# Pool engine's recording of each batch's top experts: the key mask built in two instructions through a scratch tile

A Trainium2 kernel in raw Bass, reviewed for correctness before it was run.

## The reference

~~~python
import numpy as np
import jax
import jax.numpy as jnp
def _softmax(x, axis=-1):
    return jax.nn.softmax(x, axis=axis)
def _gelu(x):
    return jax.nn.gelu(x, approximate=True)
def _silu(x):
    return jax.nn.silu(x)
def _sigmoid(x):
    return jax.nn.sigmoid(x)
def _layernorm(x, axis=-1, eps=1e-05):
    m = jnp.mean(x, axis=axis, keepdims=True)
    v = jnp.var(x, axis=axis, keepdims=True)
    return (x - m) / jnp.sqrt(v + eps)
def _scatter_add(tgt, idx, src, axis=0):
    return tgt.at[idx].add(src)
def _segment_sum(src, seg, n):
    return jax.ops.segment_sum(src, seg, n)
kernel_name = 'mk_flamingo_gated_d1_seqx_r4_7540d6'
def setup_inputs(seed: int=0):
    np.random.seed(seed)
    _w = jnp.asarray
    def _rec_inputs():
        import jax
        import jax.numpy as jnp
        _rk = jax.random.key(seed)
        x = 7.22e-05 + 1 * jax.random.normal(jax.random.fold_in(_rk, 1), (64, 128, 512), jnp.float32)
        _lenS = 128 - jax.random.randint(jax.random.fold_in(_rk, 7), (64,), 0, max(1, 128 // 4) + 1, jnp.int32)
        _lenS2 = 128 - jax.random.randint(jax.random.fold_in(_rk, 8), (64,), 0, max(1, 128 // 4) + 1, jnp.int32)
        _ctx_512P = jax.random.normal(jax.random.fold_in(_rk, 11), (64, 16, 128), jnp.float32)
        _ctx_512c = jax.random.dirichlet(jax.random.fold_in(_rk, 511), 0.3 * jnp.ones((16,), jnp.float32), (64, 128))
        _ctx_512t = jnp.einsum('bsk,bkd->bsd', _ctx_512c, _ctx_512P)
        _ctx_512t = _ctx_512t * jax.lax.rsqrt(jnp.mean(jnp.square(_ctx_512t)) + 1e-12) * 0.953939
        ctx_512 = -0.000514642 + 1.00011 * (_ctx_512t + 0.3 * jax.random.normal(jax.random.fold_in(_rk, 611), (64, 128, 128), jnp.float32))
        _g = jax.random.normal(jax.random.fold_in(_rk, 9001), (2, 1), jnp.float32)
        _g = jnp.sign(_g) * jnp.maximum(jnp.abs(_g), 1.0) + (_g == 0) * 1.0
        g_xattn = _g[0]
        g_ffn = _g[1]
        return (x, ctx_512, g_xattn, g_ffn)
    x, ctx_512, g_xattn, g_ffn = _rec_inputs()
    def _L0_xattn_setup():
        import jax, jax.numpy as jnp
        import numpy as np
        import math
        NUM_Q_HEADS = 32
        NUM_KV_HEADS = 8
        key = jax.random.key(seed)
        k1, k2, k3 = jax.random.split(key, 3)
        B, S, E = (2, 512, 512)
        kv_E = NUM_KV_HEADS * (E // NUM_Q_HEADS)
        q = jax.random.normal(k1, (B, S, E), dtype=jnp.float32)
        k = jax.random.normal(k2, (B, S, kv_E), dtype=jnp.float32)
        v = jax.random.normal(k3, (B, S, kv_E), dtype=jnp.float32)
        return {'q': q, 'k': k, 'v': v}
    _L0_xattn_all = _L0_xattn_setup()
    _L0_xattn_in = {k: v for k, v in _L0_xattn_all.items() if k in ()}
    del _L0_xattn_all
    def _L0_ffn_setup():
        import jax, jax.numpy as jnp
        import numpy as np
        B, S, H = (1, 256, 512)
        E, K = (32, 4)
        F, FS = (352, 1408)
        CAP = 64
        def silu(x):
            return x * jax.nn.sigmoid(x)
        key = jax.random.key(seed)
        ks = jax.random.split(key, 9)
        sc = 0.02
        return {'hidden_states': jax.random.normal(ks[0], (B, S, H), jnp.float32), 'Wr': jax.random.normal(ks[1], (H, E), jnp.float32) * sc, 'Wg': jax.random.normal(ks[2], (E, H, F), jnp.float32) * sc, 'Wu': jax.random.normal(ks[3], (E, H, F), jnp.float32) * sc, 'Wd': jax.random.normal(ks[4], (E, F, H), jnp.float32) * sc, 'Wsg': jax.random.normal(ks[5], (H, FS), jnp.float32) * sc, 'Wsu': jax.random.normal(ks[6], (H, FS), jnp.float32) * sc, 'Wsd': jax.random.normal(ks[7], (FS, H), jnp.float32) * sc, 'Wse': jax.random.normal(ks[8], (H, 1), jnp.float32) * sc}
    _L0_ffn_all = _L0_ffn_setup()
    _L0_ffn_in = {k: v for k, v in _L0_ffn_all.items() if k in ('Wr', 'Wg', 'Wu', 'Wd', 'Wsg', 'Wsu', 'Wsd', 'Wse')}
    del _L0_ffn_all
    return {'x': x, 'ctx_512': ctx_512, 'g_xattn': g_xattn, 'g_ffn': g_ffn, 'L0_ffn_Wr': _L0_ffn_in['Wr'], 'L0_ffn_Wg': _L0_ffn_in['Wg'], 'L0_ffn_Wu': _L0_ffn_in['Wu'], 'L0_ffn_Wd': _L0_ffn_in['Wd'], 'L0_ffn_Wsg': _L0_ffn_in['Wsg'], 'L0_ffn_Wsu': _L0_ffn_in['Wsu'], 'L0_ffn_Wsd': _L0_ffn_in['Wsd'], 'L0_ffn_Wse': _L0_ffn_in['Wse']}
def reference(x, ctx_512, g_xattn, g_ffn, L0_ffn_Wr, L0_ffn_Wg, L0_ffn_Wu, L0_ffn_Wd, L0_ffn_Wsg, L0_ffn_Wsu, L0_ffn_Wsd, L0_ffn_Wse):
    import jax
    import jax.numpy as jnp
    def _L0_xattn_ref(q, k, v):
        import jax, jax.numpy as jnp
        import numpy as np
        import math
        NUM_Q_HEADS = 32
        NUM_KV_HEADS = 8
        B, S, E = q.shape
        H, KV = (NUM_Q_HEADS, NUM_KV_HEADS)
        D = E // H
        G = H // KV
        scale = math.sqrt(D)
        qh = q.reshape(B, S, KV, G, D).transpose(0, 2, 3, 1, 4)
        kh = k.reshape(B, S, KV, D).transpose(0, 2, 1, 3)
        vh = v.reshape(B, S, KV, D).transpose(0, 2, 1, 3)
        scores = jnp.einsum('bkgsd,bktd->bkgst', qh, kh) / scale
        weights = jax.nn.softmax(scores, axis=-1)
        out = jnp.einsum('bkgst,bktd->bkgsd', weights, vh)
        return out.transpose(0, 3, 1, 2, 4).reshape(B, S, E)
    def _L0_ffn_ref(hidden_states, Wr, Wg, Wu, Wd, Wsg, Wsu, Wsd, Wse):
        import jax, jax.numpy as jnp
        import numpy as np
        B, S, H = (1, 256, 512)
        E, K = (32, 4)
        F, FS = (352, 1408)
        CAP = 64
        def silu(x):
            return x * jax.nn.sigmoid(x)
        b, s_len, h = hidden_states.shape
        x = hidden_states.reshape(-1, h)
        T = x.shape[0]
        probs = jax.nn.softmax(x @ Wr, axis=-1)
        topw, topi = jax.lax.top_k(probs, K)
        topw = topw / jnp.sum(topw, axis=-1, keepdims=True)
        shared = silu(x @ Wsg) * (x @ Wsu) @ Wsd
        shared = shared * jax.nn.sigmoid(x @ Wse)
        sel = topi.reshape(-1)
        w = topw.reshape(-1)
        tok = jnp.repeat(jnp.arange(T), K)
        oh = jax.nn.one_hot(sel, E, dtype=jnp.int32)
        pos = (jnp.cumsum(oh, axis=0) * oh).sum(-1) - 1
        valid = (pos < CAP).astype(x.dtype)
        posc = jnp.clip(pos, 0, CAP - 1)
        xe = jnp.zeros((E, CAP, h), x.dtype).at[sel, posc].add(x[tok] * valid[:, None])
        g = silu(jnp.einsum('ech,ehf->ecf', xe, Wg))
        u = jnp.einsum('ech,ehf->ecf', xe, Wu)
        ye = jnp.einsum('ecf,efh->ech', g * u, Wd)
        y_pair = ye[sel, posc] * (w * valid)[:, None]
        out = shared.at[tok].add(y_pair)
        return out.reshape(b, s_len, h)
    x = x + jnp.tanh(g_xattn[0]) * _L0_xattn_ref(_layernorm(x, axis=-1), ctx_512, ctx_512)
    x = x + jnp.tanh(g_ffn[0]) * _L0_ffn_ref(_layernorm(x, axis=-1), L0_ffn_Wr, L0_ffn_Wg, L0_ffn_Wu, L0_ffn_Wd, L0_ffn_Wsg, L0_ffn_Wsu, L0_ffn_Wsd, L0_ffn_Wse)
    return x
_drawn_inputs = setup_inputs
def setup_inputs(seed=0):
    import zlib
    import numpy as np
    out = dict(_drawn_inputs(seed))
    spreads = {}
    factors = {'L0_ffn_Wr': 8.0,
     'L0_ffn_Wg': 8.0,
     'L0_ffn_Wu': 8.0,
     'L0_ffn_Wd': 8.0,
     'L0_ffn_Wse': 64.0,
     'L0_ffn_Wsg': 5.636,
     'L0_ffn_Wsu': 5.511,
     'L0_ffn_Wsd': 5.522}
    for name, (base, spread) in spreads.items():
        noise = np.random.default_rng([zlib.crc32(name.encode()), seed]).standard_normal(out[name].shape)
        drawn = base * np.exp(spread * noise) if base else spread * noise
        out[name] = jnp.asarray(drawn.astype(out[name].dtype))
    for name, factor in factors.items():
        out[name] = (out[name] * factor).astype(out[name].dtype)
    return out
~~~

## The kernel before

This version passed the check below.

Parts that the change does not touch are left out, as marked.

~~~python
import concourse.bass as bass
from concourse import mybir
from contextlib import ExitStack
F32 = mybir.dt.float32
F32R = mybir.dt.float32r
U32 = mybir.dt.uint32
I32 = mybir.dt.int32
ALU = mybir.AluOpType
ACT = mybir.ActivationFunctionType
AX = mybir.AxisListType
NB, S, E = 64, 128, 512
NH, NKV, D = 32, 8, 16
G = NH // NKV
KC = E // 128
TOK = NB * S
NE, TOPK, CAP = 32, 4, 64
FE, FS = 352, 1408
FC = FS // 128
NF = (5, 6)
EPS = 1e-5
FILLER, MARK = 3.0e38, 3.2e38
NC = 4
ROW = E + 2 * TOPK
TILE = 512
NT = TOK // TILE
TB = TILE // S
NPAIR = NE // 2
FEC = [(0, 128), (128, 128), (256, FE - 256)]
WA = 128 * NF[0]
WCH = WA // (NB // 2)
HT = TILE // 2
NW, NX = 7, 7
# ... lines 33 to 35 left out
ORDER = (B11, B21, T2, T1, T3, B22, T4)
def wait(eng, sem, value):
    if not isinstance(value, int) or value > 0:
        eng.wait_ge(sem, value)
def alone(eng, sem):
    eng.sem_inc(sem, 1)
class Count:
# ... lines 43 to 70 left out
def build(nc, x, ctx_in, g_xattn, g_ffn, Wr, Wg, Wu, Wd, Wsg, Wsu, Wsd, Wse, out):
    x_t = x
    out_rows = out.rearrange("b s e -> (b s) e")
    xn_dram = nc.dram_tensor("xn_rows", (TOK + 1, ROW), F32, kind="Internal").ap()
    xT_dram = nc.dram_tensor("xn_cols", (KC, 128, TOK), F32, kind="Internal").ap()
    stack = ExitStack()
    with stack:
        def maker(scope):
            def sb(name, shape, dt=F32):
                return scope.enter_context(nc.sbuf_tensor(name, shape, dt))
            def ps(name, shape, dt=F32):
                return scope.enter_context(nc.psum_tensor(name, shape, dt))
            def sem(name):
                return scope.enter_context(nc.semaphore(name))
# ... lines 85 to 91 left out
        gate_s = sb("gate_s", [128, NB])
        top = sb("top", [128, 2, NB * TOPK])
        top_val, top_idx = top[:, 0, :], top[:, 1, :]
        gate_z = sb("gate_z", [128, NB])
        WORK = TOK // 4
        chosen = sb("chosen", [128, NB, NE])
        rows = sb("rows", [128, TB, E])
        x_first = rows[:, :, :].rearrange("p j n -> p (j n)").rearrange("p (k t) -> p k t", k=KC)
        ws_h = sb("ws_h", [128, NW, 2, WA], F32R)
        def twice(sb, name, shape):
            with ExitStack() as first:
                raw = first.enter_context(nc.sbuf_tensor(name + "_raw", shape, F32))
            return raw, sb(name + "_l", shape, F32R)
        ws_raw, ws_l = twice(sb, "ws", [128, NW, 2, WA])
        with ExitStack() as scope:
            sb, ps, sem = maker(scope)
            xs = [sb(f"xs{i}", [128, E]) for i in range(2)]
            xres = [sb(f"xres{i}", [128, E]) for i in range(2)]
            kv = [sb(f"kv{i}", [128, NKV * D]) for i in range(2)]
            vals = [sb(f"vals{i}", [128, NKV, 32]) for i in range(2)]
            ks = sb("ks", [128, NKV, 64])
            qraw = [sb(f"qraw{i}", [128, E]) for i in range(2)]
            qs = [sb(f"qs{i}", [128, NC, G, 2, 64]) for i in range(2)]
            qt = [sb(f"qt{i}", [128, NC, G * 128], F32R) for i in range(2)]
            kt = [sb(f"kt{i}", [128, NC, 2 * 128], F32R) for i in range(2)]
            probs = [sb(f"probs{i}", [128, 2 * 512]) for i in range(4)]
            ot_sb = [sb(f"ot_sb{i}", [128, 512]) for i in range(2)]
            o_sb = sb("o_sb", [128, E])
            rec = sb("rec", [128, 16])
            x2 = [sb(f"x2_{i}", [128, E]) for i in range(2)]
            xn = [sb(f"xn_{i}", [128, E]) for i in range(2)]
            xnT = [sb(f"xnT{i}", [128, KC, 128]) for i in range(2)]
            wr = sb("wr", [128, KC, NE + 1])
            negmax = [sb(f"negmax{i}", [128, 16]) for i in range(2)]
            mt = [sb(f"mt{i}", [16, 128], F32R) for i in range(2)]
            st1, st2 = sb("st1", [128, 6]), sb("st2", [128, 6])
            mv1 = [sb(f"mv1_{i}", [128, 2]) for i in range(2)]
            mv2 = [sb(f"mv2_{i}", [128, 2]) for i in range(2)]
            ve1, rs1 = sb("ve1", [128, 1]), sb("rs1", [128, 1])
            ve2, rs2 = sb("ve2", [128, 1]), sb("rs2", [128, 1])
            mhalf = sb("mhalf", [128, 1])
            lg = [sb(f"lg{i}", [128, NE + 1 + TOPK]) for i in range(2)]
            marked = [sb(f"marked{i}", [128, NE + 1 + TOPK]) for i in range(2)]
            v8 = [sb(f"v8_{i}", [128, 8 + TOPK]) for i in range(2)]
            i8 = [sb(f"i8_{i}", [128, 8], U32) for i in range(2)]
            gx, gf = sb("gx", [128, 1]), sb("gf", [128, 1])
            key_of = sb("key_of", [128, NB])
            wst = sb("wst", [128, NW, 2, WCH])
            wst_cols = wst[:, :, :, :].rearrange("p c k n -> p (c k) n")
            p_max = ps("p_max", [128, 2, 512])
            p_exp = ps("p_exp", [128, 2, 512])
            p_tq = ps("p_tq", [128, 512])
            p_pv = ps("p_pv", [128, 512])
            p_ot = ps("p_ot", [128, 512])
            p_mt = ps("p_mt", [16, 128])
            x_in = [sem(f"x_in{i}") for i in range(2)]
            kv_in = [sem(f"kv_in{i}") for i in range(2)]
            xres_in = [sem(f"xres_in{i}") for i in range(2)]
            v_in = [sem(f"v_in{i}") for i in range(2)]
            mrow_in = [sem(f"mrow_in{i}") for i in range(2)]
            x2_out = [sem(f"x2_out{i}") for i in range(2)]
            xn_out = [sem(f"xn_out{i}") for i in range(2)]
            xnT_out = [sem(f"xnT_out{i}") for i in range(2)]
            wr_in, g_in = sem("wr_in"), sem("g_in")
            spare_d, spare_p, spare_s = sem("spare_d"), sem("spare_p"), sem("spare_s")
            consts, tanh_done = sem("consts"), sem("tanh_done")
            pads, id0 = sem("pads"), sem("id0")
            wst_in, wsum_done, whi_done, wlo_done, x_first_in = sem("wst_in"), sem("wst_sums"), sem("whi_done"), sem("wlo_done"), sem("x_first_in")
            rs1_done, rs2_done, qraw_done = sem("rs1_done"), sem("rs2_done"), sem("qraw_done")
            top_done, kept, fillers = sem("top_done"), sem("kept"), sem("fillers")
            stat1, stat2 = sem("stat1"), sem("stat2")
            ks_done, qs_done, xn_done = sem("ks_done"), sem("qs_done"), sem("xn_done")
            pool_chain, dve_chain = sem("pool_chain"), sem("dve_chain")
            tq_mm, k_mm, p1_mm, p2_mm = sem("tq_mm"), sem("k_mm"), sem("p1_mm"), sem("p2_mm")
            pv_mm, ot_mm, mt_mm = sem("pv_mm"), sem("ot_mm"), sem("mt_mm")
            xnT_mm, lg_mm = sem("xnT_mm"), sem("lg_mm")
            max_done, exp_done, tq_done = sem("max_done"), sem("exp_done"), sem("tq_done")
            kt_done, pv_done, mt_done = sem("kt_done"), sem("pv_done"), sem("mt_done")
            ot_done, x2_done, xnT_done, lg_done = sem("ot_done"), sem("x2_done"), sem("xnT_done"), sem("lg_done")
            FIRST, LAST = 7, 61
            def iterations(eng, body, count=None):
                for b in range(FIRST):
                    body(Batch((b - 1) // 2, b - 2 * ((b - 1) // 2)))
                start = count.at if count else 0
                with eng.Fori((FIRST - 1) // 2, (LAST - 1) // 2) as pair:
                    if count:
                        count.turn = (pair - (FIRST - 1) // 2) * count.per_turn
                    body(Batch(pair, 1))
                    body(Batch(pair, 2))
                if count:
                    assert count.at - start == count.per_turn, count.at - start
# ... lines 183 to 190 left out
            def w_cols(tensor, pair):
                return tensor[:, :, :, :].rearrange("p c k n -> p (c k) n")[:, :, bass.ts(pair, WCH)]
            block = scope.enter_context(nc.Block())
            @block.sync
            def _(sp):
                sp.dma_start(wr[:, :, 0:NE], Wr.rearrange("(k p) e -> p k e", p=128)).then_inc(wr_in, 16)
                sp.dma_start(wr[:, :, NE:NE + 1], Wse.rearrange("(k p) e -> p k e", p=128),
                             allow_slow_non_contiguous=True).then_inc(wr_in, 16)
                sp.dma_start(gx[:, :], g_xattn.rearrange("(a n) -> a n", a=1).to_broadcast([128, 1])).then_inc(g_in, 16)
                sp.dma_start(gf[:, :], g_ffn.rearrange("(a n) -> a n", a=1).to_broadcast([128, 1])).then_inc(g_in, 16)
                def load_in(b):
                    wait(sp, qraw_done, b.n - 1)
# ... lines 203 to 205 left out
                def body(B):
# ... lines 207 to 210 left out
                    for c in range(NC):
# ... lines 212 to 216 left out
                        if c == 0:
# ... lines 218 to 220 left out
                            if (B - 3).ok:
                                b = B - 3
                                wait(sp, xn_done, b.n + 1)
                                sp.dma_start(xn_dram[bass.ts(b.n, 128), 0:E], xn[b.par][:, :]).then_inc(xn_out[b.par], 16)
                        if c == 1:
                            if B.ok:
# ... lines 227 to 230 left out
                            if (B - 3).ok:
                                b = B - 3
                                wait(sp, xnT_done, b.n + 1)
                                alone(sp, spare_s)
                                sp.dma_start(xT_dram[:, :, bass.ts(b.n, 128)].rearrange("k p t -> p k t"), xnT[b.par][:, :, :]).then_inc(xnT_out[b.par], 16)
                        if c == 1 and weights_load(B):
                            wait(sp, wlo_done, B.pair)
                            alone(sp, spare_s)
                            for w, src in enumerate((Wsg, Wsu)):
                                sp.dma_start(wst_cols[:, KC * w:KC * w + KC, :], src.rearrange("(k p) n -> p k n", p=128)[:, :, bass.ts(B.pair, WCH)]).then_inc(wst_in, 16)
                        if c == 2 and (B + 3).ok:
                            load_in(B + 3)
                        if c == 2 and (B - 2).ok:
                            b = B - 2
                            wait(sp, x2_done, b.n + 1)
                            sp.dma_start(out_rows[bass.ts(b.n, 128), :], x2[b.par][:, :]).then_inc(x2_out[b.par], 16)
                    if isinstance(B.n, int) and B.n == LAST:
                        for i in range(2):
# ... lines 249 to 256 left out
            def _(pool):
# ... lines 258 to 262 left out
                pool.wait_ge(id0, 2)
                nc.gpsimd.iota(key_of[:, :], pattern=[[-S, NB]], base=TOK, channel_multiplier=-1,
                               allow_small_or_imprecise_dtypes=True).then_inc(id0, 1)
                pool.wait_ge(id0, 3)
                pool.wait_ge(pads, 8)
                chain = Count(pool_chain)
                def inverse_root(b, stat, mv, ve, rs, used, done):
                    pool.wait_ge(stat, b.n + 1)
                    alone(pool, spare_p)
                    chain.inc(nc.gpsimd.tensor_scalar(ve[:, :], mv[b.par][:, 1:2], EPS, None, ALU.add))
                    chain.wait(pool)
                    wait(pool, used, b.n)
                    alone(pool, spare_p)
                    nc.gpsimd.tensor_tensor(rs[:, :], ve[:, :], mhalf[:, :], ALU.pow).then_inc(done, 1)
                def k_stacks(b):
                    pool.wait_ge(kv_in[b.par], 16 * (b.half + 1))
                    wait(pool, k_mm, b.n)
                    alone(pool, spare_p)
                    kin = kv[b.par][:, :].rearrange("p (g d) -> p g d", d=D)
                    nc.gpsimd.tensor_scalar(ks[:, :, 16:32].bitcast(F32R), kin, 1.0, 0.0, ALU.mult, ALU.add)
                    chain.inc(nc.gpsimd.tensor_scalar(ks[:, :, 48:64].bitcast(F32R), kin, 1.0, 0.0, ALU.mult, ALU.add))
                    chain.wait(pool)
                    nc.gpsimd.tensor_tensor(ks[:, :, 32:48], kin, ks[:, :, 16:32], ALU.subtract).then_inc(ks_done, 1)
                def q_stacks(b):
                    pool.wait_ge(qraw_done, b.n + 1)
                    wait(pool, tq_mm, 4 * (b.n - 1))
                    alone(pool, spare_p)
                    def stack(part, g2):
                        return qs[b.par][:, :, :, g2, 16 * part:16 * part + 16]
                    def heads(g2):
                        return qraw[b.par][:, :].rearrange("p (c g i d) -> p c g i d", g=2, i=G, d=D)[:, :, g2, :, :]
                    for part in (1, 2):
                        for g2 in range(2):
                            last = nc.gpsimd.tensor_scalar(stack(part, g2).bitcast(F32R), heads(g2), 1.0, 0.0, ALU.mult, ALU.add)
                    chain.inc(last)
                    chain.wait(pool)
                    for g2 in range(2):
                        last = nc.gpsimd.tensor_tensor(stack(3, g2), heads(g2), stack(1, g2), ALU.subtract)
                    last.then_inc(qs_done, 1)
                def weight_sums(pair):
                    def w(c):
                        return wst[:, c, :, :]
                    pool.wait_ge(wst_in, 32 * (pair + 1))
                    alone(pool, spare_p)
                    chain.inc(nc.gpsimd.tensor_tensor(w(S3), w(A11), w(A21), ALU.subtract))
                    chain.wait(pool)
                    alone(pool, spare_p)
                    chain.inc(nc.gpsimd.tensor_tensor(w(S1), w(A21), w(A22), ALU.add))
                    chain.wait(pool)
                    alone(pool, spare_p)
                    chain.inc(nc.gpsimd.tensor_tensor(w(S2), w(S1), w(A11), ALU.subtract))
                    chain.wait(pool)
                    alone(pool, spare_p)
                    nc.gpsimd.tensor_tensor(w(S4), w(A12), w(S2), ALU.subtract).then_inc(wsum_done, 1)
                def take_top(b):
                    pool.wait_ge(top_done, b.n + 1)
                    alone(pool, spare_p)
                    nc.gpsimd.tensor_copy(top_val[:, bass.ts(b.n, TOPK)], v8[b.par][:, 0:TOPK])
                    nc.gpsimd.tensor_copy(gate_z[:, bass.ts(b.n, 1)], lg[b.par][:, NE:NE + 1])
                    nc.gpsimd.tensor_copy(top_idx[:, bass.ts(b.n, TOPK)], i8[b.par][:, 0:TOPK])
                    nc.gpsimd.tensor_scalar(chosen[:, bass.ts(b.n, 1), :].rearrange("p a e -> p (a e)"), marked[b.par][:, 0:NE],
                                            MARK, key_of[:, bass.ts(b.n, 1)], ALU.is_equal, ALU.mult).then_inc(kept, 1)
                def body(B):
                    if isinstance(B.n, int) and B.n == 0:
                        inverse_root(B, stat1, mv1, ve1, rs1, qraw_done, rs1_done)
                        k_stacks(B)
                        q_stacks(B)
                        inverse_root(B + 1, stat1, mv1, ve1, rs1, qraw_done, rs1_done)
                    if (B + 1).ok:
                        k_stacks(B + 1)
                        q_stacks(B + 1)
                    if (B - 5).ok:
                        take_top(B - 5)
                    if (B + 2).ok:
                        inverse_root(B + 2, stat1, mv1, ve1, rs1, qraw_done, rs1_done)
                    if (B - 2).ok:
                        inverse_root(B - 2, stat2, mv2, ve2, rs2, xn_done, rs2_done)
                    if weights_load(B):
                        weight_sums(B.pair)
                    if weights_split(B):
                        pool.wait_ge(whi_done, B.pair)
                        alone(pool, spare_p)
                        nc.gpsimd.tensor_tensor(w_cols(ws_l, B.pair - 1), wst_cols, w_cols(ws_h, B.pair - 1).bitcast(F32), ALU.subtract).then_inc(wlo_done, 1)
                chain.per_turn = 2 * (1 + 1 + 1 + 1) + 3
                iterations(pool, body, chain)
                take_top(Batch((NB - 2) // 2, 1))
            @block.scalar
            def _(act):
                act.wait_ge(g_in, 32)
                nc.scalar.activation(tanh_x[:, :], gx[:, :], ACT.Tanh).then_inc(tanh_done, 1)
                nc.scalar.activation(tanh_f[:, :], gf[:, :], ACT.Tanh).then_inc(tanh_done, 1)
                act.wait_ge(pads, 8)
                def k_evac(b):
                    act.wait_ge(k_mm, b.n + 1)
                    wait(act, p2_mm, 4 * (b.n - 1))
                    nc.scalar.activation(kt[b.par][0:64, :, 0:128], p_pv[0:64, :].rearrange("p (c t) -> p c t", c=NC), ACT.Copy)
                    nc.scalar.activation(kt[b.par][64:128, :, 128:256], p_pv[64:128, :].rearrange("p (c t) -> p c t", c=NC),
                                         ACT.Copy).then_inc(kt_done, 1)
                def q_evac(b, c):
                    act.wait_ge(tq_mm, 4 * b.n + c + 1)
                    wait(act, p2_mm, 4 * (b.n - 2) + c + 1)
                    nc.scalar.activation(qt[b.par][:, c, :], p_tq[:, :], ACT.Copy).then_inc(tq_done, 1)
                def pv_evac(b, s):
                    act.wait_ge(pv_mm, 2 * b.n + s + 1)
                    wait(act, ot_mm, 2 * (b.n - 1) + s + 1)
                    nc.scalar.activation(ot_sb[s][:, :], p_pv[:, :], ACT.Copy).then_inc(pv_done, 1)
                def body(B):
# ... lines 370 to 405 left out
            def _(dve):
# ... lines 407 to 420 left out
                for i in range(2):
                    nc.vector.memset(lg[i][:, NE + 1:NE + 1 + TOPK], FILLER)
                    nc.vector.memset(v8[i][:, 8:8 + TOPK], FILLER).then_inc(fillers, 1)
                dve.wait_ge(fillers, 2)
# ... lines 425 to 428 left out
                def aggregate(b, st, count, mv, done):
                    dve.wait_ge(dve_chain, count)
                    alone(dve, spare_d)
                    nc.vector.bn_aggr(mv[b.par][:, :], st[:, :]).then_inc(done, 1)
                def stats_x(b):
                    dve.wait_ge(x_in[b.par], 16 * (b.half + 1))
                    return stats(xs[b.par][:, :], st1)
                def layer_norm(b, source, mv, rs, ready, target, done):
                    dve.wait_ge(ready, b.n + 1)
                    nc.vector.tensor_scalar(target[b.par][:, :], source[b.par][:, :], mv[b.par][:, 0:1], rs[:, 0:1],
                                            ALU.subtract, ALU.mult).then_inc(done, 1)
                def norm_x(b):
                    wait(dve, qs_done, b.n - 1)
# ... lines 442 to 448 left out
                def normalise(b, s, count):
# ... lines 450 to 452 left out
                    ov = o_sb[:, 256 * s:256 * s + 256].rearrange("p (q i d) -> p i q d", q=4, i=G)
                    rv = rec[:, :].rearrange("p (i q) -> p i q", i=G).unsqueeze(3).to_broadcast([128, G, 4, D])
                    nc.vector.tensor_tensor(ov, p_out()[:, :, :, 0:D], rv, ALU.mult).then_inc(ot_done, 1)
                def body(B):
                    if isinstance(B.n, int) and B.n == 0:
# ... lines 458 to 460 left out
                    for c in range(NC):
                        if c == 2 and (B - 2).ok:
# ... lines 463 to 466 left out
                            nc.vector.scalar_tensor_tensor(x2[b.par][:, :], o_sb[:, :], tanh_x[:, 0:1], xres[b.par][:, :],
                                                           ALU.mult, ALU.add).then_inc(x2_done, 1)
                        if c == 2 and (B - 4).ok:
                            b = B - 4
                            dve.wait_ge(lg_mm, b.n + 1)
                            wait(dve, kept, b.n - 1)
                            nc.vector.tensor_copy(lg[b.par][:, 0:NE + 1], p_ot[:, 0:NE + 1]).then_inc(lg_done, 1)
                        if c == 1:
                            if (B - 2).ok:
# ... lines 476 to 495 left out
                        if c == 2 and (B - 4).ok:
                            dve.wait_ge(lg_done, (B - 4).n + 1)
                            alone(dve, spare_d)
                            chain.inc(nc.vector.max(v8[B.par][:, 0:8], lg[B.par][:, 0:NE]))
                            top_count = chain.value()
                        if c == 2 and (B - 2).ok:
                            aggregate(B - 2, st2, x2_stats, mv2, stat2)
                        if c == 2 and (B - 4).ok:
                            dve.wait_ge(dve_chain, top_count)
                            alone(dve, spare_d)
                            nc.vector.max_index(i8[B.par][:, :], v8[B.par][:, 0:8], lg[B.par][:, 0:NE])
                        if c == 3 and (B - 1).ok:
                            normalise(B - 1, 0, invert_sums(B - 1, 0))
# ... lines 509 to 513 left out
                        if c == 3 and (B - 4).ok:
                            nc.vector.match_replace(marked[B.par][:, :], v8[B.par][:, :].rearrange("p (a k) -> p a k", k=TOPK)[:, 0:3:2, :],
                                                    lg[B.par][:, :], MARK).then_inc(top_done, 1)
                chain.per_turn = 2 * (1 + 1 + 1 + 2)
                iterations(dve, body, chain)
            @block.tensor
            def _(pe):
# ... lines 521 to 558 left out
                def body(B):
# ... lines 560 to 562 left out
                    for c in range(NC):
# ... lines 564 to 584 left out
                        if c == 2 and (B - 4).ok:
# ... lines 586 to 589 left out
                            for k in range(KC):
                                for j in range(4):
                                    last = mm(p_ot[32 * j:32 * j + 32, 0:NE + 1], xnT[b.par][:, k, 32 * j:32 * j + 32], wr[:, k, :],
                                              start=(k == 0), stop=(k == KC - 1))
                            last.then_inc(lg_mm, 1)
# ... lines 595 to 619 left out
        with ExitStack() as scope:
# ... lines 621 to 644 left out
            edn = ew[:, 0:2 * 3 * E].rearrange("p (h c n) -> p h c n", h=2, c=3)
            spare = chosen[:, :, :].rearrange("p b e -> p (b e)")
            gate, act_g = spare[:, 0:TILE], spare[:, TILE:2 * TILE]
            sum16, up2 = spare[:, 2 * TILE:2 * TILE + HT], spare[:, 2 * TILE + HT:3 * TILE]
# ... lines 649 to 658 left out
            first = part(CAP)
            merge = part(4 * CAP)[0:NE, :]
            firsts = part(CAP)[0:NE, :]
            toks = part(CAP)[0:NE, :]
            halves = part(2 * NPAIR)[0:CAP, :].rearrange("p (h i) -> p h i", h=2)
            dv = part(NB * TOPK).rearrange("p (b k) -> p b k", k=TOPK)
# ... lines 665 to 707 left out
            def tiles(eng, body):
                def two(part, m, p):
                    for j in range(2):
                        t = Tile(part, 2 * m + j)
                        t.flip = j * t.nf % 2
                        pair = Pair(p, 0, 1, 2, 4) if j == 0 and p is not None else None
                        body(t, pair, p if j == 1 else None)
                two(0, 0, None)
                two(0, 1, None)
                two(0, 2, 0)
                with eng.Fori(3, NT // 2 - 1) as m:
# ... lines 719 to 721 left out
                with eng.Fori(1, 5) as m:
                    two(1, m, m + 6)
                two_last = [(10, Pair(11, 0, 1, 2, 4), None), (11, Pair(12, 2, 3, 4, 5), 11), (12, Pair(13, 2, 3, 4, 5), 12),
                            (13, Pair(14, 2, 3, 4, 5), 13), (14, Pair(15, 2, 3, 4, 5), 14), (15, None, 15)]
                for i, pair, adds in two_last:
                    body(Tile(1, i), pair, adds)
# ... lines 728 to 746 left out
            def _(sp):
# ... lines 748 to 751 left out
                def load_x(i, at, sem):
                    k, t, place = at
                    sp.dma_start(x_raw[:, place, :, :],
                                 xT_dram[2 * k:2 * k + 2, :, bass.ts(2 * i + t, HT)].rearrange("k p t -> p k t")).then_inc(sem, 16)
                def load_rows(i):
                    sp.dma_start(rows[:, :, :], out_rows[bass.ts(i, TILE), :].rearrange("(j p) n -> p j n", p=128)).then_inc(rows_in, 16)
                def load_down(slot, chunk):
                    sp.dma_start(wd_raw[:, slot, :], Wsd[128 * chunk:128 * chunk + 128, :]).then_inc(wd_in[slot], 16)
# ... lines 760 to 767 left out
                def body(T, pair, adds):
# ... lines 769 to 780 left out
                    if pair:
                        sp.wait_ge(eu_mm, pair.p + 1)
                        for h in range(2):
                            sp.dma_start(edn[:, h, 0:2, :], Wd[2 * pair.p + h][0:256, :].rearrange("(c p) n -> p c n", p=128)).then_inc(edn_in, 16)
                            sp.dma_start(edn[0:FE - 256, h, 2, :], Wd[2 * pair.p + h][256:FE, :]).then_inc(edn_in, 16)
                    if adds is not None:
                        sp.wait_ge(eo_out, 32 * (adds + 1))
                    load_rows(T.i)
# ... lines 789 to 816 left out
                    else:
                        sp.wait_ge(add_done, TB * T.n + TB)
                        sp.dma_start(out_rows[bass.ts(T.i, TILE), :].rearrange("(j p) n -> p j n", p=128), rows[:, :, :]).then_inc(rows_out, 16)
                        if T.at(0, NT - 1):
                            for f in range(NF[0]):
                                load_down(d_slot(1, f + 1), NF[0] + 1 + f)
                        sp.wait_ge(rows_out, 16 * (T.n + 1))
                        alone(sp, spare_s2)
                tiles(sp, body)
            @block.gpsimd
            def _(pool):
# ... lines 828 to 864 left out
                def gather_x(p):
                    wait(pool, xeT_mm, p)
                    wait(pool, cur_w_set, p)
                    alone(pool, spare_p2)
                    nc.gpsimd.tensor_copy(cur_idx[:, :], slot_idx[:, bass.ts(p, 1)]).then_inc(idx_set, 1)
                    pool.wait_ge(idx_set, p + 1)
                    alone(pool, spare_p2)
                    nc.gpsimd.indirect_dma_start(out=xe[:, :], out_offset=None, in_=xn_dram,
                                                 in_offset=bass.IndirectOffsetOnAxis(ap=cur_idx[:, 0:1], axis=0)).then_inc(xe_in, 16)
                def expert(p, rows_before, more):
                    if more:
                        gather_x(p + 1)
                    for h in range(2):
                        last = nc.gpsimd.tensor_copy(cur_tok[h][:, :], half_tok[:, h, bass.ts(p, 1)])
                    last.then_inc(cur_set, 1)
                    pool.wait_ge(cur_set, p + 1)
                    pool.wait_ge(rows_out, 16 * rows_before)
                    alone(pool, spare_p2)
                    for h in range(2):
                        nc.gpsimd.indirect_dma_start(out=eo[:, :], out_offset=None, in_=out_rows,
                                                     in_offset=bass.IndirectOffsetOnAxis(ap=cur_tok[h][:, 0:1], axis=0),
                                                     bounds_check=TOK - 1, oob_is_err=False).then_inc(eo_in, 16)
                        pool.wait_ge(eo_done, 2 * p + h + 1)
                        alone(pool, spare_p2)
                        nc.gpsimd.indirect_dma_start(out=out_rows, out_offset=bass.IndirectOffsetOnAxis(ap=cur_tok[h][:, 0:1], axis=0),
                                                     in_=eo[:, :], in_offset=None,
                                                     bounds_check=TOK - 1, oob_is_err=False).then_inc(eo_out, 16)
                        pool.wait_ge(eo_out, 32 * p + 16 * h + 16)
                        alone(pool, spare_p2)
                gather_x(0)
                expert(0, 5, True)
# ... lines 896 to 993 left out
            def _(dve):
# ... lines 995 to 1015 left out
                def route_start():
                    tv = top_val.rearrange("p (b k) -> p b k", k=TOPK)
                    nc.vector.tensor_scalar(zc, gate_z[:, :], -87.0, None, ALU.max)
                    nc.vector.tensor_tensor(dv[:, :, :], tv, tv[:, :, 0:1].to_broadcast([128, NB, TOPK]), ALU.subtract).then_inc(dv_done, 1)
                    nc.vector.tensor_copy(route[:, :, 0:TOPK], top_idx.rearrange("p (b k) -> p b k", k=TOPK))
                def route_gates():
                    dve.wait_ge(ew_done, 2)
                    link(nc.vector.tensor_scalar(ez, ez, 1.0, None, ALU.add))
                    link(nc.vector.reciprocal(zc, ez))
                    link(nc.vector.tensor_scalar(gate_s[:, :], zc, tanh_f[:, 0:1], None, ALU.mult))
                def route_weights():
# ... lines 1027 to 1029 left out
                    nc.vector.tensor_tensor(route[:, :, TOPK:2 * TOPK], route[:, :, TOPK:2 * TOPK],
                                            wrec.unsqueeze(2).to_broadcast([128, NB, TOPK]), ALU.mult).then_inc(route_done, 1)
                def merge_eight(r):
                    link(nc.vector.max(firsts[:, 8 * r:8 * r + 8], merge))
                    if r < CAP // 8 - 1:
                        link(nc.vector.match_replace(merge, firsts[:, 8 * r:8 * r + 8], merge, 0.0))
                def route_step(n):
# ... lines 1037 to 1055 left out
                    if n == 19:
                        nc.vector.tensor_scalar(toks, firsts, -1.0, float(TOK), ALU.mult, ALU.add).then_inc(toks_done, 1)
                def route_end():
                    dve.wait_ge(tok_mm, 1)
# ... lines 1060 to 1065 left out
                def scale_rows(e):
# ... lines 1067 to 1069 left out
                    wait(dve, eo_done, 2 * p)
                    nc.vector.tensor_scalar(y0, p_x[0:CAP, :], cur_w[0:CAP, 0:1], None, ALU.mult).then_inc(y_done, 1)
                    nc.vector.tensor_scalar(y1, p_x[CAP:2 * CAP, :], cur_w[CAP:2 * CAP, 0:1], None, ALU.mult).then_inc(y_done, 1)
                def add_rows(p, h, y):
                    dve.wait_ge(y_done, 2 * p + h + 1)
                    dve.wait_ge(eo_in, 32 * p + 16 * h + 16)
                    nc.vector.tensor_tensor(eo[:, :], y, eo[:, :], ALU.add).then_inc(eo_done, 1)
                def work(T, f, e, adds):
# ... lines 1078 to 1081 left out
                    if e and f == e.gu + 1:
                        dve.wait_ge(esilu_done, e.p + 1)
                        dve.wait_ge(eu_mm, e.p + 1)
                        nc.vector.tensor_tensor(eh[:, :], p_x[:, 0:FE], eh[:, :], ALU.mult).then_inc(eh_done, 1)
                        nc.vector.tensor_copy(cur_e[:, :], e_of[:, bass.ts(e.p, 1)]).then_inc(cur_e_set, 1)
                    if e and f == e.dn:
                        dve.wait_ge(cur_e_set, e.p + 1)
                        dve.wait_ge(xe_in, 16 * (e.p + 1))
                        nc.vector.tensor_scalar(weq[:, :], xe[:, E:E + TOPK], cur_e[:, 0:1], None, ALU.is_equal).then_inc(weq_done, 1)
                        dve.wait_ge(weq_done, 2 * e.p + 1)
                        nc.vector.tensor_tensor(weq[:, :], weq[:, :], xe[:, E + TOPK:ROW], ALU.mult).then_inc(weq_done, 1)
                        dve.wait_ge(weq_done, 2 * e.p + 2)
                        nc.vector.tensor_reduce(cur_w[:, :], weq[:, :], AX.X, ALU.add).then_inc(cur_w_set, 1)
# ... lines 1095 to 1100 left out
                    if f == T.nf - 1:
                        wait(dve, add_done, TB * T.n)
                        nc.vector.tensor_copy(cur_g[:, :], gate_s[:, bass.ts(T.i, TB)]).then_inc(wcur_set, 1)
                def products(T, f):
                    s, bank = T.step + f, p_a[:, (T.flip + f) % 2, 0:HT]
# ... lines 1106 to 1110 left out
                    dve.wait_ge(silu1_done, s + 1)
                    nc.vector.tensor_tensor(act_g[:, 0:HT], bank, act_g[:, 0:HT], ALU.mult).then_inc(h1_done, 1)
                    dve.wait_ge(silu2_done, s + 1)
                    dve.wait_ge(c22_done, s + 1)
                    nc.vector.tensor_tensor(act_g[:, HT:TILE], up2, act_g[:, HT:TILE], ALU.mult).then_inc(h2_done, 1)
                def low(T, f):
                    s = T.step + f
# ... lines 1118 to 1121 left out
                def add_acc(T, j):
# ... lines 1123 to 1126 left out
                    nc.vector.scalar_tensor_tensor(rows[:, j, :], acc[:, j % 2, :], cur_g[:, j:j + 1], rows[:, j, :],
                                                   ALU.mult, ALU.add).then_inc(add_done, 1)
                def body(T, e, adds):
                    if T.at(0, 0):
# ... lines 1131 to 1177 left out
            def _(pe):
# ... lines 1179 to 1209 left out
                def body(T, e, adds):
# ... lines 1211 to 1265 left out
                    if T.at(0, 3):
                        pe.wait_ge(toks_done, 1)
                        tr(p_y[0:CAP, 0:NE], toks, ident[0:NE, 0:NE]).then_inc(tok_mm, 1)
                    for j in range(2, TB):
                        pe.wait_ge(add_done, TB * T.n + j - 1)
# ... lines 1271 to 1277 left out
_INS = ['x', 'ctx_512', 'g_xattn', 'g_ffn', 'L0_ffn_Wr', 'L0_ffn_Wg', 'L0_ffn_Wu', 'L0_ffn_Wd', 'L0_ffn_Wsg', 'L0_ffn_Wsu',
        'L0_ffn_Wsd', 'L0_ffn_Wse']
_OUTS = [((NB, S, E), 'float32')]
def kernel(**inputs):
# ... lines 1282 to 1287 left out
    for name in _INS:
        a = _np.ascontiguousarray(inputs[name])
        arrays[f"in_{name}_dram"] = a
        args.append(nc.dram_tensor(f"in_{name}_dram", a.shape, _mybir.dt.from_np(a.dtype), kind="ExternalInput").ap())
    for i, (shape, dtype) in enumerate(_OUTS):
        dt = _mybir.dt.from_np(_np.dtype(dtype))
        args.append(nc.dram_tensor(f"out_{i}_dram", shape, dt, kind="ExternalOutput").ap())
# ... lines 1295 to 1299 left out
~~~

## The change

`take_top` copies a finished batch's top values, indices and gate logit out of the rotating buffers and writes a key into `chosen` for every selected expert. The change replaces the fused compare-and-multiply with two steps. A compare against `MARK` goes into a new 32-column tile `is_top`, and a multiply by the batch's column of `key_of`, broadcast over the experts, follows. `kept` now rides on the compare, the last reader of the rotating buffers, so Vector gets those buffers back without waiting for the multiply.

~~~diff
--- before.py
+++ after.py
@@ -133,8 +133,9 @@
             lg = [sb(f"lg{i}", [128, NE + 1 + TOPK]) for i in range(2)]
             marked = [sb(f"marked{i}", [128, NE + 1 + TOPK]) for i in range(2)]
             v8 = [sb(f"v8_{i}", [128, 8 + TOPK]) for i in range(2)]
             i8 = [sb(f"i8_{i}", [128, 8], U32) for i in range(2)]
+            is_top = sb("is_top", [128, NE])
             gx, gf = sb("gx", [128, 1]), sb("gf", [128, 1])
             key_of = sb("key_of", [128, NB])
             wst = sb("wst", [128, NW, 2, WCH])
             wst_cols = wst[:, :, :, :].rearrange("p c k n -> p (c k) n")
@@ -319,10 +320,13 @@
                     alone(pool, spare_p)
                     nc.gpsimd.tensor_copy(top_val[:, bass.ts(b.n, TOPK)], v8[b.par][:, 0:TOPK])
                     nc.gpsimd.tensor_copy(gate_z[:, bass.ts(b.n, 1)], lg[b.par][:, NE:NE + 1])
                     nc.gpsimd.tensor_copy(top_idx[:, bass.ts(b.n, TOPK)], i8[b.par][:, 0:TOPK])
-                    nc.gpsimd.tensor_scalar(chosen[:, bass.ts(b.n, 1), :].rearrange("p a e -> p (a e)"), marked[b.par][:, 0:NE],
-                                            MARK, key_of[:, bass.ts(b.n, 1)], ALU.is_equal, ALU.mult).then_inc(kept, 1)
+                    nc.gpsimd.tensor_scalar(is_top[:, :], marked[b.par][:, 0:NE], MARK, None, ALU.is_equal).then_inc(kept, 1)
+                    pool.wait_ge(kept, b.n + 1)
+                    alone(pool, spare_p)
+                    nc.gpsimd.tensor_tensor(chosen[:, bass.ts(b.n, 1), :].rearrange("p a e -> p (a e)"), is_top[:, :],
+                                            key_of[:, bass.ts(b.n, 1)].to_broadcast([128, NE]), ALU.mult)
                 def body(B):
                     if isinstance(B.n, int) and B.n == 0:
                         inverse_root(B, stat1, mv1, ve1, rs1, qraw_done, rs1_done)
                         k_stacks(B)
~~~

## The check

The check is the build for the chip, then a run in the instruction-level simulator with its race detector on. The run must end, and the outputs must be finite and agree with the reference within bounds. The ways it can end:

A. it passes
B. a data race: two accesses to the same memory (SBUF, PSUM or DRAM) that nothing orders, a PSUM bank conflict among them
C. a semaphore race: a wait that different increments can meet, or an increment or clear that is not ordered with a wait and can change what the wait sees
D. deadlock or hang: instructions wait on each other for ever, whether the build finds the cycle, the simulator stops, or the run times out
E. NaN or inf turns up in an output or on the way
F. wrong values: finite, but they differ from the reference by more than the check allows
G. a read of memory that was never written or still holds another tile's data, or an access out of bounds
H. the build refuses the kernel: no space, an operand or instruction that the hardware rules do not allow, or a check of the builder such as low-precision accumulation
I. the chip stops the program with an error

## The review, before the run

**Release of v8, lg, i8 and marked.** The three copies and the compare are the only Pool readers, and the compare is the last of them. It carries `.then_inc(kept, 1)`. Vector reuses `lg[b.par]` only after `wait(dve, kept, b.n - 1)`, which means `take_top(b-2)` has passed its compare. The `max`, `max_index` and `match_replace` writes follow that wait. The multiply reads only `is_top` and `key_of`, so moving the increment forward releases nothing early. Safe.

**Counts.** `kept` still rises once per batch, to 64. Pool's new `pool.wait_ge(kept, b.n + 1)` needs exactly the increment of the compare just issued, so it cannot deadlock. All increments come from one in-order engine. `pool_chain` is untouched, so `chain.per_turn = 2 * (1 + 1 + 1 + 1) + 3` still holds. `spare_p` gains 64 increments and nothing shown waits on it.

**Read after write on is_top.** The multiply reads what the compare wrote on the same engine. The Trainium skill's GPSIMD page says consecutive Pool instructions are no barrier between the cores. The new wait closes this case.

**Write after read on is_top.** This deserves the least trust. There is one tile, and the multiply has no increment.
- Steady state: between multiply b and compare b+1, Pool runs `inverse_root`, whose `chain.inc` and `chain.wait` prove that a later Pool instruction has finished. The existing code already relies on in-order completion, since only the last of the four `q_stacks` casts is signalled.
- Tail: `inverse_root(B - 2, ...)` last runs at B = 65. `take_top(61)` at B = 66, `take_top(62)` at B = 67 and the trailing `take_top(63)` have no such wait between them.
- `top_done` does not help. `match_replace(62)` depends only on `kept >= 61`, and `match_replace(63)` on `kept >= 62`, which is compare 61, issued before multiply 61.

So the pairs multiply 61/compare 62 and multiply 62/compare 63 rest on Pool program order alone. Each core serves the same 16 partitions of every instruction and takes instructions in order. A later compare therefore cannot overwrite lanes that the earlier multiply has yet to read on that core. The hazard is real only if the detector demands a semaphore for a same-engine write after read. The author guards such cases elsewhere (`wait(dve, add_done, TB * T.n)` before `cur_g`, `wait(dve, eo_done, 2 * p)` before `y0`), so that remains possible.

**Visibility of chosen.** The multiply is unsignalled, and batch 63's is Pool's last instruction in the first block. Each batch writes its own 32 columns, and the visible uses of `chosen` outside `take_top` are in the second phase. No visible code waits for `kept` to reach 64 in the old version either. The end of the block must therefore already order the last Pool writes, including `top_val` and `gate_z` for batch 63. The same ordering covers the multiply.

**Build.** `is_top` costs 128 bytes per partition in the first scope. The visible tiles there plus the persistent ones add up to about 188,000 bytes, against roughly 208 KiB usable per the Trainium skill's SBUF page; a few allocations are not shown. `to_broadcast` from a size-1 dimension is already used for `wrec` and `tv`. Run-time offsets on both an output and an input of a Pool `tensor_tensor` already occur in the `ws_l` subtraction. Both operands are F32 in SBUF starting at partition 0, and no PSUM is touched.

**Uninitialised reads.** `is_top` is fully written, [128, 32], before each read. `key_of` is covered by `pool.wait_ge(id0, 3)`.

**Numerics.** The compare gives 0 or 1. Multiplying by integer keys up to 8192 is exact, and the result equals the fused form.

Chances: A 0.60, B 0.31, C 0.01, D 0.01, E 0.005, F 0.015, G 0.01, H 0.03, I 0.01.

Forecast: A.

## The result

The version failed with a data race.

~~~text
RaceCondition: Single-core race (core 0)
WRITE(is_top) without proper synchronization with prior op READ(is_top) which is Pool instruction #1311, but this WRITE is only synchronized with Pool instructions through #1310.
Prior Instruction I-1087 :  PL TensorTensor out=[dt.float32@chosen_set+1952:[[2048, 128], [1, 32]]] in=[dt.float32@is_top_set:[[32, 128], [1, 32]], dt.float32@key_of_set+61:[[64, 128], [0, 32]]] op=AluOpType.mult 
Current Instruction I-1093 :  PL TensorScalarPtr out=[dt.float32@is_top_set:[[32, 128], [1, 32]]] in=[dt.float32@marked0_set:[[37, 128], [1, 32]], 320000000000000000000000000000000000000] op0=AluOpType.is_equal reverse0=False op1=AluOpType.bypass reverse1=False apply_transpose=False is_tensor_scalar_addr=False is_scalar_tensor_tensor=False is_tensor_tensor_scan=False negate_second_output=False  update:S[kept]++1
~~~

## The repair

A later version passed the same check. Against the failing version:

~~~diff
--- before.py
+++ after.py
@@ -128,19 +128,19 @@
             mv1 = [sb(f"mv1_{i}", [128, 2]) for i in range(2)]
             mv2 = [sb(f"mv2_{i}", [128, 2]) for i in range(2)]
             ve1, rs1 = sb("ve1", [128, 1]), sb("rs1", [128, 1])
             ve2, rs2 = sb("ve2", [128, 1]), sb("rs2", [128, 1])
             mhalf = sb("mhalf", [128, 1])
             lg = [sb(f"lg{i}", [128, NE + 1 + TOPK]) for i in range(2)]
             marked = [sb(f"marked{i}", [128, NE + 1 + TOPK]) for i in range(2)]
             v8 = [sb(f"v8_{i}", [128, 8 + TOPK]) for i in range(2)]
             i8 = [sb(f"i8_{i}", [128, 8], U32) for i in range(2)]
-            is_top = sb("is_top", [128, NE])
+            is_top = [sb(f"is_top{i}", [128, NE]) for i in range(2)]
             gx, gf = sb("gx", [128, 1]), sb("gf", [128, 1])
             key_of = sb("key_of", [128, NB])
             wst = sb("wst", [128, NW, 2, WCH])
             wst_cols = wst[:, :, :, :].rearrange("p c k n -> p (c k) n")
             p_max = ps("p_max", [128, 2, 512])
             p_exp = ps("p_exp", [128, 2, 512])
             p_tq = ps("p_tq", [128, 512])
             p_pv = ps("p_pv", [128, 512])
             p_ot = ps("p_ot", [128, 512])
@@ -315,22 +315,22 @@
                     chain.wait(pool)
                     alone(pool, spare_p)
                     nc.gpsimd.tensor_tensor(w(S4), w(A12), w(S2), ALU.subtract).then_inc(wsum_done, 1)
                 def take_top(b):
                     pool.wait_ge(top_done, b.n + 1)
                     alone(pool, spare_p)
                     nc.gpsimd.tensor_copy(top_val[:, bass.ts(b.n, TOPK)], v8[b.par][:, 0:TOPK])
                     nc.gpsimd.tensor_copy(gate_z[:, bass.ts(b.n, 1)], lg[b.par][:, NE:NE + 1])
                     nc.gpsimd.tensor_copy(top_idx[:, bass.ts(b.n, TOPK)], i8[b.par][:, 0:TOPK])
-                    nc.gpsimd.tensor_scalar(is_top[:, :], marked[b.par][:, 0:NE], MARK, None, ALU.is_equal).then_inc(kept, 1)
+                    nc.gpsimd.tensor_scalar(is_top[b.par][:, :], marked[b.par][:, 0:NE], MARK, None, ALU.is_equal).then_inc(kept, 1)
                     pool.wait_ge(kept, b.n + 1)
                     alone(pool, spare_p)
-                    nc.gpsimd.tensor_tensor(chosen[:, bass.ts(b.n, 1), :].rearrange("p a e -> p (a e)"), is_top[:, :],
+                    nc.gpsimd.tensor_tensor(chosen[:, bass.ts(b.n, 1), :].rearrange("p a e -> p (a e)"), is_top[b.par][:, :],
                                             key_of[:, bass.ts(b.n, 1)].to_broadcast([128, NE]), ALU.mult)
                 def body(B):
                     if isinstance(B.n, int) and B.n == 0:
                         inverse_root(B, stat1, mv1, ve1, rs1, qraw_done, rs1_done)
                         k_stacks(B)
                         q_stacks(B)
                         inverse_root(B + 1, stat1, mv1, ve1, rs1, qraw_done, rs1_done)
                     if (B + 1).ok:
                         k_stacks(B + 1)
~~~

## Which parts matter

Each of these was run through the same check:

- only the part of the repair at lines 324 to 327 (from `nc.gpsimd.tensor_scalar(is_top[:, :], marked[b.par][:, 0:NE], MARK, No`) of the failing version: was refused by the build ("IndexError: too many indices for AP: access pattern is 1-dimensional, but 2 were indexed /   line 351, in _: iterations(pool, body, chain) /   line 175, in iterations: body(Batch((b - 1) // 2, b - 2 * ((b - 1) // 2)))")

## Why

The change adds one scratch tile, `is_top = sb("is_top", [128, NE])`. In every `take_top` the compare writes it and the multiply reads it. The compare carries `.then_inc(kept, 1)`, and `pool.wait_ge(kept, b.n + 1)` orders the multiply after it. The multiply carries no increment. Nothing orders that read before the next compare's write unless a later Pool instruction signals and is waited on.

**Which pair.** The prior instruction writes `chosen_set+1952`. At 32 columns a batch this is 1952 / 32 = 61, and its key operand is `key_of_set+61`, so it is the multiply of batch 61. The next write of `is_top` is the compare of batch 62, which agrees with its operand `marked0_set` and with `update:S[kept]++1`.

**Why the earlier batches are clean.** `take_top(B - 5)` for batch b runs at B = b + 5.
- After it, `inverse_root(B - 2, ...)` handles batch b + 3. Its `chain.inc` and `chain.wait` make Pool wait for an instruction issued after multiply b.
- That call needs b + 3 ≤ 63, so b ≤ 60.
- `inverse_root(B + 2, ...)` stops earlier, at b ≤ 56.

Batch 61 is therefore the first multiply with no such wait behind it, and the tool stops there.

**What compare 62 is ordered with.**
- Pool's own wait for `kept` ≥ 62, in `take_top(61)`, covers compare 61.
- `top_done` ≥ 63 goes back to `match_replace` of batch 62. In the visible code its only wait on `take_top` is `wait(dve, kept, b.n - 1)`, that is `kept` ≥ 61, which is compare 60.

Both stop short of multiply 61. This fits the message: the write is synchronized through #1310, and the read is #1311.

**The repair.** `is_top` becomes two tiles chosen by `b.par`. Compare b now overwrites the tile that multiply b − 2 read. Between the two stands compare b − 1, issued after that multiply, and `take_top(b - 1)` waits for its increment of `kept`. For compare 63 this is `kept` ≥ 63, from compare 62, which follows multiply 61. A wait on a later Pool compute instruction covers the earlier compute ones, as the tool's "through" wording implies. This is a real ordering, not a silenced check: the existing wait now reaches far enough.

The declaration and the two indexed uses are all part of the cure. The run with only the uses was refused with "IndexError: too many indices for AP", because `is_top[b.par]` then indexes a single tensor. That shows only that the uses need the declaration. The repair has no unrelated lines.

**Not settled.** Some helpers, such as `weights_load` and `weights_split`, are left out. That they put no wait on a later Pool instruction between multiply 61 and compare 62 follows from the message, not from their text. Multiply 62 and compare 63 would form a second racing pair by the same count, but the tool stopped before showing it. That #1310 is compare 61 is inferred from code order.

## On a chip

Probably only the checker objects. The Trainium skill's GPSIMD Engine Reference says each core serves the same 16 partitions of every instruction and starts the next one after finishing its share, so a core should have read its lanes of `is_top` before it overwrites them; the stale reads measured there involve partitions that a different core wrote. No chip run of this kernel is shown.

## The review in hindsight

The review found the cause and the exact pair, "multiply 61/compare 62", and gave the correct reason that neither `inverse_root` nor `top_done` covers it. It then chose A, with B at 0.31.

The condition "The hazard is real only if the detector demands a semaphore for a same-engine write after read" was fair; the step that went wrong was to settle on A on the strength of an argument about lanes on the Pool cores. That argument concerns the chip, while the check was a race detector. The review left the detector's rule open and leaned towards leniency without settling it from the code.

The code pointed the other way. In the same paragraph the review quotes `wait(dve, add_done, TB * T.n)` before the copy into `cur_g`, where Vector waits for its own earlier readers, and `wait(dve, eo_done, 2 * p)` before `y0`, where Vector again waits for its own reads. As far as the visible code shows, both would be needless if program order on one engine counted as ordering for a write after a read. Together with the finding that no visible wait reached multiply 61, they should have decided for B.

The rest held up: release of the rotating buffers, the count of `kept`, and the read after write on `is_top`.

## What to carry to other kernels

When one instruction is split in two through a scratch tile, check both directions: the read after the write, and the next write after the last read, on the same engine too: this race detector refused a same-engine write after a read that no wait covered. A wait covers instructions only up to the one that carries the increment, so a reader issued after that increment is not covered. Check the drain trips separately: here the waits of neighbouring work protected every batch through 60 and were gone at 61. With two tiles used in turn on one engine, check that each trip, the drain trips included, waits on an instruction issued after the previous trip's read.
